# A change to a kernel

A Trainium2 kernel in Tile for eight cores. Each change is traced through the code before it is run; then its result is given, and at the end why.

## The inputs

From the reference program:

~~~python
kernel_name = 'mk_xattn_ffn_d1_seqx_r2_eda8ad'
~~~

The reference program's inputs, by name, type and shape, before any split over the cores:

~~~text
x: bfloat16 [2, 2048, 512]
ctx_1024: bfloat16 [2, 77, 512]
L0_xattn_Wq: bfloat16 [512, 512]
L0_xattn_Wk: bfloat16 [512, 512]
L0_xattn_Wv: bfloat16 [512, 512]
L0_xattn_Wp: bfloat16 [512, 512]
L0_xattn_bp: bfloat16 [512]
L0_xattn_lq1: bfloat16 [16]
L0_xattn_lk1: bfloat16 [16]
L0_xattn_lq2: bfloat16 [16]
L0_xattn_lk2: bfloat16 [16]
L0_xattn_subln_w: bfloat16 [32]
L0_ffn_gate_w: bfloat16 [8, 512]
L0_ffn_w_gate: bfloat16 [8, 2048, 512]
L0_ffn_w_up: bfloat16 [8, 2048, 512]
L0_ffn_w_down: bfloat16 [8, 512, 2048]
~~~

## The kernel

This version passes the check below. Parts that the changes do not touch are left out, as marked.

~~~python
import contextlib
import itertools
import math
import concourse.bass as bass
from concourse.libnrt import PhysicalAddress, get_dma_mask_from_physical, logical_to_physical_core_id
from concourse import mybir
from concourse.kernels.custom_comms.mesh import (
    tile_mesh_allgather_device,
    tile_mesh_alltoall_device,
)
F32 = mybir.dt.float32
BF = mybir.dt.bfloat16
I32 = mybir.dt.int32
I16 = mybir.dt.int16
ALU = mybir.AluOpType
ACTF = mybir.ActivationFunctionType
AX = mybir.AxisListType
PE, DVE, ACTE, POOL, SPE = (getattr(mybir.EngineType, n) for n in ("PE", "DVE", "Activation", "Pool", "SP"))
GROUPS = [list(range(8))]
LAM_INIT = 0.8 - 0.6 * math.exp(-0.3 * 4)
EPS = 1e-5
C8 = ("core_a", "core_b", "hbm")
def input_shard_spec():
    return {
        "x": (None, C8, None),
        "L0_ffn_w_gate": (C8, None, None),
        "L0_ffn_w_up": (C8, None, None),
        "L0_ffn_w_down": (C8, None, None),
    }
def kernel(tc, ins, outs):
    nc = tc.nc
    out = outs[0]
    with (
        tc.sbuf_pool(name="const", bufs=1) as cp,
        tc.sbuf_pool(name="work", bufs=2) as wp,
        tc.sbuf_pool(name="one", bufs=1) as op,
        tc.psum_pool(name="psum", bufs=3) as pp,
    ):
        Kernel(tc, nc, ins, out, cp, wp, op, pp).run()
class Side:
    def __init__(self, *gens):
        self.gens = list(gens)
    def step(self, n=1):
        while n > 0 and self.gens:
            try:
                next(self.gens[0])
                n -= 1
            except StopIteration:
                self.gens.pop(0)
    def drain(self):
        self.step(1 << 30)
def drive(main, side, rate):
    acc = 0.0
    for own in main:
        acc += rate if own is None else own
        n = int(acc)
        acc -= n
        side.step(n)
COLS = (((0, 256), (256, 256)), ((0, 256), (256, 128), (384, 128)))
class Kernel:
    def __init__(self, tc, nc, ins, out, cp, wp, op, pp):
        self.tc, self.nc, self.ins, self.out = tc, nc, ins, out
        self.cp, self.wp, self.op, self.pp = cp, wp, op, pp
    def big(self, dt=F32, n=1024, name="big"):
        return self.pp.tile([128, n], dt, tag="big", bufs=2, name=name)
    def sm(self, dt=F32, name="sm"):
        return self.pp.tile([128, 512], dt, tag="sm", bufs=1, name=name)
    def py(self, dt=F32, name="py"):
        return self.pp.tile([128, 512], dt, tag="py", bufs=1, name=name)
    def rt(self, n=512, dt=F32, name="rt"):
        return self.pp.tile([128, n], dt, tag="rt", bufs=2, name=name)
    def run(self):
# ... lines 73 to 81 left out
            self.start(prep)
        o = self.att_o(0)
        self.emit(prep, self.att_qt_g(1))
        for _ in range(3):
            next(o)
        q = self.att_q(1)
        for _ in range(3):
            next(q)
        with self.tc.issue_after(self.squared):
            self.emit(q)
        for _ in range(3):
            next(o)
        m = self.att_s(1)
        with self.tc.issue_after(self.scaled):
            for _ in range(2):
                next(m)
        self.emit(o)
        n = len(self.nc.cur_bb.bb.instructions)
        self.exchange(0)
        for i in self.nc.cur_bb.bb.instructions[n:]:
            if i.engine == POOL:
                self.tc.add_manual_dep(i, self.keyed.name, mybir.DependencyInfo(
                    mybir.DependencyClass.NoSync, mybir.DependencyReason.DATA), reason="issue order")
        with self.tc.issue_after(self.mid):
            for _ in range(2):
                next(m)
        with self.tc.issue_after(self.split):
            self.emit(m)
        r = self.route(0)
        next(r)
        next(r)
        next(r)
        with self.tc.issue_after(self.count):
            self.emit(self.values(1))
        self.emit(r)
        with self.tc.issue_after(self.valid), self.tc.issue_after(self.signs):
            self.emit(self.att_m_g(1))
        m = self.att_exp(1)
        next(m)
        with self.tc.issue_after(self.ranks):
            for _ in range(3):
                next(m)
        with self.tc.issue_after(self.slots):
            self.emit(m)
        with self.tc.issue_after(self.exped):
            self.nc.scalar.preload_act_table_set("silu_and_others")
        o, f = self.att_o(1), self.ffn(0)
        next(o)
        next(o)
        self.gather_dma(0)
        with self.tc.issue_after(self.fetch):
            self.clear()
        next(f)
        next(f)
        self.emit(o, self.exchange_g(1), self.route(1))
        self.gather_dma(1)
        for _ in range(18):
            next(f)
        for k in range(4):
            with self.tc.issue_after(self.down):
                self.gather(1, (k,))
            next(f)
        self.emit(f)
        f, c = self.ffn(1), itertools.chain(self.combine(0), self.combine(1))
        next(f)
        for _ in range(10):
            next(f)
            next(c)
        self.emit(c, f)
    def emit(self, *gens):
        for g in gens:
            for _ in g:
                pass
    def start(self, prep):
        self.spare = self.rt
        self.consts()
        self.maxima()
        self.warm(10)
        self.emit(self.att_ln(0))
        self.nc.scalar.activation(out=self.gc[:], in_=self.gw[:], func=ACTF.Copy, accum_out=self.gs[:])
        self.selector(1)
        self.ctx_t()
        self.warm(3)
        self.att_qt(0)
        self.front()
        c = self.consts_route()
        next(prep)
        next(c)
        next(prep)
        self.emit(c, self.values(0))
        next(self.exp0)
        next(self.exp0)
        ln = self.att_ln(1)
        self.emit(ln, self.exp0, self.keys_g(1))
    def att_m_g(self, b):
        self.att_m(b)
        yield
    def front(self):
        q, m, k0, k1 = self.att_q(0), self.att_s(0), self.keys_g(0, (0,)), self.keys_g(0, (1,))
        next(k0)
        next(q)
        self.emit(k0)
        next(q)
        next(m)
        self.emit(k1)
        for _ in range(3):
            next(q)
            next(m)
        next(q)
        self.att_m_half(0, 0)
        next(m)
        next(m)
        self.exp0 = self.att_exp(0)
        next(self.exp0)
        next(self.exp0)
        self.att_m_half(0, 1)
    def selector(self, b):
        (self.nc.vector if b == 0 else self.nc.gpsimd).tensor_scalar(
            out=self.kaug[b][96:128, :, :, :].rearrange("p c h k -> p (c h) k")[:, 0:32, :],
            in0=self.ident[96:128, 96:128].unsqueeze(2).broadcast_to([32, 32, 77]),
            scalar1=-1.0, scalar2=None, op0=ALU.mult)
    def ln1_alt(self, b):
        nc, wp, x = self.nc, self.wp, self.xs[b]
        xn = self.xn[b] = wp.tile([128, 2, 512], BF, name="xn")
        sm = wp.tile([128, 2, 2], F32, name="lasm", bufs=1)
        for j in range(2):
            nc.scalar.activation(out=xn[:, j, :], in_=x[:, j, :], func=ACTF.Copy, accum_out=sm[:, 0, j:j + 1])
            yield
        for j in range(2):
            nc.scalar.activation(out=xn[:, j, :], in_=x[:, j, :], func=ACTF.Square, accum_out=sm[:, 1, j:j + 1])
            yield
        nc.gpsimd.tensor_scalar(out=sm[:], in0=sm[:], scalar1=1.0 / 512, scalar2=None, op0=ALU.mult)
        m2 = wp.tile([128, 2], F32, name="lam2", bufs=1)
        nc.gpsimd.tensor_tensor(out=m2[:], in0=sm[:, 0, :], in1=sm[:, 0, :], op=ALU.mult)
        nc.gpsimd.tensor_tensor(out=m2[:], in0=sm[:, 1, :], in1=m2[:], op=ALU.subtract)
        nc.gpsimd.tensor_scalar(out=m2[:], in0=m2[:], scalar1=0.0, scalar2=None, op0=ALU.max)
        yield
        yield
        rs = wp.tile([128, 2], F32, name="lnrs")
        nc.scalar.activation(out=rs[:], in_=m2[:], func=ACTF.Ln, bias=self.epst[:, 0:1])
        nc.scalar.activation(out=rs[:], in_=rs[:], func=ACTF.Exp, scale=-0.5)
        nb = wp.tile([128, 2], F32, name="lanb", bufs=1)
        nc.gpsimd.tensor_tensor(out=nb[:], in0=sm[:, 0, :], in1=rs[:], op=ALU.mult)
        nc.gpsimd.tensor_scalar(out=nb[:], in0=nb[:], scalar1=-1.0, scalar2=None, op0=ALU.mult)
        yield
        yield
        for j in range(2):
            nc.scalar.activation(out=xn[:, j, :], in_=x[:, j, :], func=ACTF.Identity, scale=rs[:, j:j + 1], bias=nb[:, j:j + 1])
            yield
    def warm(self, n, into=None, after=None):
        nc = self.nc
        ps = self.rt() if into is None else into
        for i in range(n):
            if i == 0 and after is not None:
                nc.tensor.matmul(ps[:, 0:after.shape[-1]], lhsT=self.zero[:, 0:128], rhs=after, start=True, stop=True)
            else:
                nc.tensor.matmul(ps[:], lhsT=self.zero[:, 0:128], rhs=self.zero[:], start=True, stop=True)
    def load(self):
        nc, cp, ins = self.nc, self.cp, self.ins
        self.xs = [cp.tile([128, 2, 512], BF, name=f"x{b}") for b in range(2)]
        self.ctx = cp.tile([77, 2, 512], BF, name="ctx")
        wall = self.op.tile([128, 4, 4, 512], BF, name="wall", tag="b16", bufs=3)
        self.wt = {n: wall[:, i, :, :] for i, n in enumerate(["Wq", "Wk", "Wv", "Wp"])}
        def ldx(b):
            nc.sync.dma_start(out=self.xs[b][:], in_=ins["x"][b, :, :].rearrange("(p j) d -> p j d", j=2))
        def ldw(n):
            nc.sync.dma_start_transpose(out=self.wt[n], in_=ins["L0_xattn_" + n][:, :])
        nc.scalar.dma_start(out=self.ctx[:], in_=ins["ctx_1024"].rearrange("b k d -> k b d"))
        self.gw = cp.tile([8, 512], BF, name="gw")
        self.gs = cp.tile([8, 1], F32, name="gs")
        self.gc = self.op.tile([8, 512], F32, name="gc", tag="abc")
        nc.scalar.dma_start(out=self.gw[:], in_=ins["L0_ffn_gate_w"][:, :])
        ldx(0)
        ldw("Wk")
        ldw("Wq")
        ldx(1)
        ldw("Wv")
        self.bp = cp.tile([1, 512], BF, name="bp")
        nc.sync.dma_start(out=self.bp[:], in_=ins["L0_xattn_bp"][:].unsqueeze(0))
        self.lv = cp.tile([1, 4, 16], BF, name="lv")
        for i, n in enumerate(["lq1", "lk1", "lq2", "lk2"]):
            nc.sync.dma_start(out=self.lv[:, i, :], in_=ins["L0_xattn_" + n][:].unsqueeze(0))
        self.sub = cp.tile([1, 32], BF, name="sub")
        nc.sync.dma_start(out=self.sub[:], in_=ins["L0_xattn_subln_w"][:].unsqueeze(0))
        ldw("Wp")
        self.wg = cp.tile([128, 4, 2048], BF, name="wg")
        self.wu = cp.tile([128, 4, 2048], BF, name="wu")
        self.wd = cp.tile([128, 16, 512], BF, name="wd")
# ... lines 270 to 272 left out
        self.agd = [nc.dram_tensor(f"agd{b}", [1024, 1024], BF) for b in range(2)]
        self.dense = [[nc.dram_tensor(f"dense{b}{h}", [2048, w], BF) for h, (_, w) in enumerate(COLS[b])] for b in range(2)]
        self.zero = cp.tile([128, 512], BF, name="zero")
    def consts(self):
        nc, cp = self.nc, self.cp
        nc.vector.memset(self.zero[:], 0.0)
        self.epst = cp.tile([128, 1], F32, name="epst")
        nc.vector.memset(self.epst[:], EPS)
        idf = cp.tile([128, 128], BF, name="idf")
        nc.gpsimd.memset(idf[:], 0.0)
# ... lines 283 to 285 left out
        self.maskk = cp.tile([96, 6], BF, name="maskk")
# ... lines 287 to 291 left out
        self.onesf = cp.tile([1, 128], F32, name="onesf")
        nc.gpsimd.memset(self.onesf[:], 1.0)
        self.vaug = {}
        for b in range(2):
            self.vaug[b] = cp.tile([77, 16, 33], BF, name=f"vaug{b}")
            nc.gpsimd.memset(self.vaug[b][:, :, 32:33], 1.0)
        self.ones = cp.tile([128, 128], BF, name="ones")
        nc.gpsimd.memset(self.ones[:], 1.0)
        self.kaug, self.qaug = [], []
        for b in range(2):
            q = [cp.tile([128, 3, 256], BF, name=f"qaug{b}{h}") for h in range(2)]
            nc.gpsimd.memset(q[1][0:96, 2, :], 0.0)
            self.qaug.append(q)
            k = cp.tile([128, 6, 6, 77], BF, name=f"kaug{b}")
# ... lines 306 to 308 left out
    def maxima(self):
        nc, cp = self.nc, self.cp
        self.mxs = [[cp.tile([128, 2, 32], BF, name=f"mx0{h}") for h in range(2)], [cp.tile([128, 2, 32], BF, name="mx1")] * 2]
        for mx in self.mxs[0]:
            nc.gpsimd.memset(mx[:], 0.0)
    def consts_route(self):
        nc, cp = self.nc, self.cp
        gc = self.gc
        self.ghl = self.op.tile([8, 2, 512], BF, name="ghl", tag="junk")
# ... lines 318 to 322 left out
        self.ones1 = cp.tile([128, 128], BF, name="ones1")
        nc.gpsimd.memset(self.ones1[:], 1.0)
        nc.gpsimd.memset(self.ones1[0:1, :], 0.0)
        self.tri = cp.tile([128, 128], BF, name="tri")
# ... lines 327 to 329 left out
        self.iotap = cp.tile([128, 1], F32, name="iotap")
        nc.gpsimd.iota(self.iotap[:], pattern=[[0, 1]], base=0, channel_multiplier=1,
                       allow_small_or_imprecise_dtypes=True)
        self.iota1 = cp.tile([128, 64], BF, name="iota1")
        nc.gpsimd.iota(self.iota1[:], pattern=[[1, 64]], base=1, channel_multiplier=0,
                       allow_small_or_imprecise_dtypes=True)
        self.k64 = cp.tile([128, 9], F32, name="k64")
        nc.gpsimd.iota(self.k64[:], pattern=[[64, 9]], base=0, channel_multiplier=0,
                       allow_small_or_imprecise_dtypes=True)
        self.mult = cp.tile([128, 3], F32, name="mult")
# ... lines 340 to 342 left out
        for b in range(2):
            v = cp.tile([128, 16, 5], BF, name=f"v5{b}")
# ... lines 345 to 350 left out
    def prep(self):
        nc, cp = self.nc, self.cp
        lp = cp.tile([1, 2, 16], F32, name="lp")
        for i in range(2):
            nc.gpsimd.tensor_tensor(out=lp[:, i, :], in0=self.lv[:, 2 * i, :], in1=self.lv[:, 2 * i + 1, :], op=ALU.mult)
        ls = cp.tile([1, 2], F32, name="ls")
        nc.vector.tensor_reduce(out=ls[:], in_=lp[:], axis=AX.X, op=ALU.add)
        nc.scalar.activation(out=ls[:], in_=ls[:], func=ACTF.Exp)
        onesf = self.onesf
        subr = cp.tile([1, 4, 32], F32, name="subr")
        nc.gpsimd.tensor_scalar(out=subr[:], in0=self.sub[:].unsqueeze(1).broadcast_to([1, 4, 32]),
                                scalar1=1.0 - LAM_INIT, scalar2=None, op0=ALU.mult)
        yield
        nl = cp.tile([1, 1], F32, name="nl")
        nc.gpsimd.tensor_tensor(out=nl[:], in0=ls[:, 1:2], in1=ls[:, 0:1], op=ALU.subtract)
        nc.gpsimd.tensor_scalar(out=nl[:], in0=nl[:], scalar1=-LAM_INIT, scalar2=None, op0=ALU.add)
        yield
        ps = self.sm()
        nc.tensor.matmul(ps[:, 0:1], lhsT=onesf[:], rhs=nl[:], start=True, stop=True)
        nc.tensor.matmul(ps[:, 1:2], lhsT=subr[:].rearrange("a b c -> a (b c)"), rhs=onesf[:, 0:1], start=True, stop=True,
                         skip_group_check=True)
        ns = cp.tile([128, 2], F32, name="ns")
        yield
        nc.vector.tensor_copy(out=ns[:], in_=ps[:, 0:2])
        self.neglam, self.subs = ns[:, 0:1], ns[:, 1:2]
        yield
    def gate_t(self):
        nc = self.nc
        pg = self.big(dt=BF, n=512)
        for d in range(4):
            for i in range(2):
                o = (d * 2 + i) * 8
                nc.tensor.transpose(pg[:, o:o + 8], self.ghl[:, i, d * 128:(d + 1) * 128], self.ident[0:8, 0:8])
        self.gwt = self.cp.tile([128, 8, 8], BF, name="gwt")
        nc.vector.tensor_copy(out=self.gwt[:].rearrange("p a b -> p (a b)"), in_=pg[:, 0:64])
    def ctx_t(self):
        nc, cp = self.nc, self.cp
        ctxt = self.ctxt = cp.tile([128, 4, 2, 77], BF, name="ctxt")
        for b in range(2):
            ps = self.ab(0, BF)
            for d in range(4):
                nc.tensor.transpose(ps[:, d * 80:d * 80 + 77], self.ctx[:, b, d * 128:(d + 1) * 128],
                                    self.ident[0:77, 0:77])
            nc.scalar.copy(out=ctxt[:, :, b, :], in_=ps[:, 0:320].rearrange("p (d k) -> p d k", d=4)[:, :, 0:77])
    def keys(self, b):
        for _ in self.keys_g(b):
            pass
    def keys_g(self, b, gs=(0, 1)):
        nc = self.nc
        for g in gs:
            ps = self.rt()
            w = 128
            for i in range(3):
                c = 3 * g + i
                rows = 96 if c < 5 else 32
                for d in range(4):
                    nc.tensor.matmul(ps[0:rows, i * w:i * w + 77], lhsT=self.wt["Wk"][:, d, c * 96:c * 96 + rows],
                                     rhs=self.ctxt[:, d, b, :], start=d == 0, stop=d == 3, skip_group_check=True)
            pool = g or b
            if pool:
                ks = self.wp.tile([96, 3, 77], BF, name="ks")
                v = ps[:, 0:3 * w].rearrange("p (c k) -> p c k", c=3)[:, :, 0:77]
                for r, cs in ((96, slice(0, 2)), (32, slice(2, 3))) if g else ((96, slice(0, 3)),):
                    nc.scalar.copy(out=ks[0:r, cs, :], in_=v[0:r, cs, :])
            yield
            for i in range(3):
                c = 3 * g + i
                nh = 6 if c < 5 else 2
                rows = nh * 16
                src = ks[0:rows, i, :] if pool else ps[0:rows, i * w:i * w + 77]
                key = (nc.gpsimd if pool else nc.vector).tensor_tensor(
                    out=self.kaug[b][0:rows, c, 0:nh, :], in0=src.unsqueeze(1).broadcast_to([rows, nh, 77]),
                    in1=self.maskk[0:rows, 0:nh].unsqueeze(2).broadcast_to([rows, nh, 77]), op=ALU.mult)
                if pool:
                    self.keyed = key.ins
                else:
                    yield
    def values(self, b):
        nc = self.nc
        v = self.vaug[b]
        ps = self.rt()
        for d in range(4):
            nc.tensor.matmul(ps[0:77, :], lhsT=self.ctxt[:, d, b, :], rhs=self.wt["Wv"][:, d, :], start=d == 0, stop=d == 3)
        yield
        (nc.scalar.copy if b else nc.vector.tensor_copy)(out=v[:, :, 0:32], in_=ps[0:77, :].rearrange("p (h d) -> p h d", d=32))
        yield
    def layernorm(self, src, dst, split=False, dve=False):
        nc, wp = self.nc, self.wp
        mv = wp.tile([128, 2, 2], F32, name="lnmv")
        st = wp.tile([128, 2, 6], F32, name="lnst")
        for j in range(2):
            nc.vector.bn_stats(out=st[:, j, :], in_=src[j])
        for j in range(2):
            nc.vector.bn_aggr(out=mv[:, j, :], in_=st[:, j, :])
        if dve:
            ve = wp.tile([128, 2], F32, name="lnve")
            nc.vector.tensor_scalar(out=ve[:], in0=mv[:, :, 1], scalar1=EPS, scalar2=None, op0=ALU.add)
            rs = self.rsqrt(ve[:], 2)
        else:
            rs = wp.tile([128, 2], F32, name="lnrs")
            nc.scalar.activation(out=rs[:], in_=mv[:, :, 1], func=ACTF.Ln, bias=self.epst[:, 0:1])
            nc.scalar.activation(out=rs[:], in_=rs[:], func=ACTF.Exp, scale=-0.5)
        yield
        if split:
            nb = wp.tile([128, 1], F32, name="lnnb")
            nc.vector.scalar_tensor_tensor(out=nb[:], in0=mv[:, 1, 0:1], scalar=-1.0, in1=rs[:, 1:2], op0=ALU.mult, op1=ALU.mult)
        for j in range(2):
            if split and j:
                nc.scalar.activation(out=dst[j], in_=src[j], func=ACTF.Identity, scale=rs[:, j:j + 1], bias=nb[:, 0:1])
            else:
                nc.vector.tensor_scalar(out=dst[j], in0=src[j], scalar1=mv[:, j, 0:1], scalar2=rs[:, j:j + 1],
                                        op0=ALU.subtract, op1=ALU.mult)
        yield
    def rsqrt(self, x, n):
        nc, wp = self.nc, self.wp
        h = wp.tile([128, n], I32, name=f"rqh{n}", bufs=1)
        nc.vector.tensor_scalar(out=h[:], in0=x.bitcast(I32), scalar1=1, scalar2=None, op0=ALU.logical_shift_right)
        y = wp.tile([128, n], I32, name=f"rqy{n}", bufs=1)
        nc.vector.tensor_scalar(out=y[:], in0=h[:], scalar1=-1.0, scalar2=float(0x5F3759DF), op0=ALU.mult, op1=ALU.add)
        y = y[:].bitcast(F32)
        t = wp.tile([128, n], F32, name=f"rqt{n}", bufs=1)
        for _ in range(2):
            nc.vector.tensor_tensor(out=t[:], in0=y, in1=y, op=ALU.mult)
            nc.vector.scalar_tensor_tensor(out=t[:], in0=t[:], scalar=-0.5, in1=x, op0=ALU.mult, op1=ALU.mult)
            ny = wp.tile([128, n], F32, name=f"rqo{n}")
            nc.vector.scalar_tensor_tensor(out=ny[:], in0=t[:], scalar=1.5, in1=y, op0=ALU.add, op1=ALU.mult)
            y = ny[:]
        return y
    def transpose4(self, src, dst, scale=None, ps=None, act=False):
        nc = self.nc
        if ps is None:
            ps = self.sm(dt=BF)
        for d in range(4):
            nc.tensor.transpose(ps[:, d * 128:(d + 1) * 128], src[:, d * 128:(d + 1) * 128], self.ident[:])
        v = ps[:].rearrange("p (d t) -> p d t", d=4)
        if act:
            nc.scalar.activation(out=dst, in_=v, func=ACTF.Copy, scale=1.0 if scale is None else scale)
        elif scale is None:
            nc.vector.tensor_copy(out=dst, in_=v)
        else:
            nc.vector.tensor_scalar(out=dst, in0=v, scalar1=scale, scalar2=None, op0=ALU.mult)
    def spot(self, b, dt=F32):
        return self.rt(dt=dt) if b else self.big(dt=dt, n=512)
    def ab(self, b, dt=F32):
        self.turn = not self.turn
        return (self.sm if self.turn else self.py)(dt=dt) if b == 0 else self.spare(dt=dt)
    def att_ln(self, b):
        x = self.xs[b]
        xn = self.xn[b] = self.wp.tile([128, 2, 512], BF, name="xn")
        yield from self.layernorm([x[:, j, :] for j in range(2)], [xn[:, j, :] for j in range(2)], dve=b == 1)
    def att_qt(self, b):
        for _ in self.att_qt_g(b):
            pass
    def att_qt_g(self, b):
        xnt = self.xnt[b] = self.wp.tile([128, 4, 256], BF, name="xnt")
        for j in range(2):
            self.transpose4(self.xn[b][:, j, :], xnt[:, :, j * 128:(j + 1) * 128], ps=self.ab(b, BF), act=b == 0 and j == 0)
            yield
    def att_q(self, b):
        nc, qa, xnt = self.nc, self.qaug[b], self.xnt[b]
        for c in range(6):
            rows = 96 if c < 5 else 32
            ps = self.ab(b)
            for d in range(4):
                nc.tensor.matmul(ps[0:rows, 0:256], lhsT=self.wt["Wq"][:, d, c * 96:c * 96 + rows],
                                 rhs=xnt[:, d, :], start=d == 0, stop=d == 3)
            nc.scalar.activation(out=qa[c // 3][0:rows, c % 3, :], in_=ps[0:rows, 0:256], func=ACTF.Copy, scale=0.25)
            yield
    def att_s(self, b):
        nc, qa, ka = self.nc, self.qaug[b], self.kaug[b]
        mxs = self.mxs[b]
        pend = None
        for c in range(6):
            nh = 6 if c < 5 else 2
            n = nh * 77
            rhs = ka[0:96, c, 0:nh, :].rearrange("p h k -> p (h k)")
            if b == 0 or c < 2:
                ps = self.big()
                for j in range(2):
                    nc.tensor.matmul(ps[:, j * 512:j * 512 + n], lhsT=qa[c // 3][0:96, c % 3, j * 128:(j + 1) * 128], rhs=rhs,
                                     start=True, stop=True)
                nc.vector.tensor_reduce(
                    out=mxs[c // 3][:, :, c * 6:c * 6 + nh],
                    in_=ps[:].rearrange("p (a f) -> p a f", a=2)[:, :, 0:n].rearrange("p a (h k) -> p a h k", h=nh),
                    axis=AX.X, op=ALU.max)
                yield
            else:
                for j in range(2):
                    ps = self.spare()
                    nc.tensor.matmul(ps[:, 0:n], lhsT=qa[c // 3][0:96, c % 3, j * 128:(j + 1) * 128], rhs=rhs,
                                     start=True, stop=True)
                    if pend is not None:
                        pend()
                        yield
                    def pend(ps=ps, j=j, c=c, nh=nh, n=n):
                        nc.vector.tensor_reduce(out=mxs[c // 3][:, j, c * 6:c * 6 + nh],
                                                in_=ps[:, 0:n].rearrange("p (h k) -> p h k", h=nh), axis=AX.X, op=ALU.max)
        if pend is not None:
            pend()
            yield
    def att_m(self, b):
        for h in range(2):
            self.att_m_half(b, h)
    def att_m_half(self, b, h):
        nc, qa = self.nc, self.qaug[b]
        pm = self.big(dt=BF) if b == 0 and h else self.ab(b, BF)
        for j in range(2):
            nc.tensor.transpose(pm[96:128, j * 128:(j + 1) * 128], self.mxs[b][h][:, j, :], self.ident[:])
        src = pm[96:128, 0:256].unsqueeze(1).broadcast_to([32, 3, 256])
        if h == b:
            nc.scalar.copy(out=qa[h][96:128, :, :], in_=src)
        else:
            nc.vector.tensor_copy(out=qa[h][96:128, :, :], in_=src)
    def att_exp(self, b):
        nc, qa, ka = self.nc, self.qaug[b], self.kaug[b]
        pt = self.pt[b] = self.op.tile([77, 32, 256], BF, name="pt", tag="b16", bufs=3)
        for g in (0, 4, 1, 5, 2, 6, 3, 7) if b else (0, 1, 4, 5, 2, 6, 3, 7):
            ps = None
            if b == 0 and g == 0:
                halves = [self.sm()[:], self.py()[:]]
            elif g == (2 if b else 1) or b and g == 3:
                halves = [self.rt()[:] for _ in range(2)]
            else:
                ps = self.big()
                halves = [ps[:, 0:512], ps[:, 512:1024]]
            for i in range(4):
                h = 4 * g + i
                c, hh = h // 6, h % 6
                nc.tensor.matmul(halves[i // 2][0:77, (i % 2) * 256:(i % 2 + 1) * 256], lhsT=ka[:, c, hh, :], rhs=qa[c // 3][:, c % 3, :],
                                 start=True, stop=True, skip_group_check=True)
            for h0, p, n in [(4 * g, ps[0:77, :], 4)] if ps is not None else [(4 * g + 2 * i, halves[i][0:77, :], 2) for i in range(2)]:
                self.exped = nc.scalar.activation(out=pt[:, h0:h0 + n, :].rearrange("p a f -> p (a f)"), in_=p, func=ACTF.Exp).ins
            yield
    def att_o(self, b):
        nc, wp, cp = self.nc, self.wp, self.cp
        x, pt = self.xs[b], self.pt[b]
        xn2 = self.xn2[b] = cp.tile([128, 2, 512], BF, name=f"xn2_{b}")
        xn2t = wp.tile([128, 4, 256], BF, name="xn2t", bufs=1)
        atts = [wp.tile([128, 512], BF, name="att") for _ in range(2)]
        un = [(j, half) for half in range(2) for j in range(2)]
        st, sqs = {}, {}
        def pv(n):
            j, half = un[n]
            if half and b == 0:
                ps = self.big()
                parts = [ps[:, 0:512], ps[:, 512:1024]]
                st[n] = [ps[:].rearrange("p (k f) -> p k f", k=2)[:, :, 0:264].rearrange("p k (h a d) -> p k h a d", h=4, a=2)]
            else:
                parts = [self.ab(b)[:] for _ in range(2)]
                st[n] = [p[:, 0:264].rearrange("p (k h a d) -> p k h a d", k=1, h=4, a=2) for p in parts]
            for kk in range(2):
                for hh in range(4):
                    hv = half * 8 + kk * 4 + hh
                    for a in range(2):
                        o = (hh * 2 + a) * 33
                        mm = nc.tensor.matmul(parts[kk][:, o:o + 33], lhsT=pt[:, a * 16 + hv, j * 128:(j + 1) * 128],
                                              rhs=self.vaug[b][:, hv, :], start=True, stop=True, skip_group_check=True)
        def s1(n):
            r2 = wp.tile([128, 2, 4], F32, name="r2")
            cc = wp.tile([128, 2, 4], F32, name="cc")
            u = wp.tile([128, 2, 4, 32], F32, name="u", bufs=4)
            e1 = wp.tile([128, 2, 4], F32, name="e1", bufs=4)
            w = 2 // len(st[n])
            for i, p in enumerate(st[n]):
                ks = slice(i * w, (i + 1) * w)
                nc.vector.reciprocal(out=r2[:, ks], in_=p[:, :, :, 1, 32])
                nc.vector.scalar_tensor_tensor(out=cc[:, ks], in0=p[:, :, :, 0, 32], scalar=self.neglam, in1=r2[:, ks],
                                               op0=ALU.mult, op1=ALU.mult)
                nc.vector.tensor_tensor(out=u[:, ks], in0=p[:, :, :, 1, 0:32],
                                        in1=cc[:, ks].unsqueeze(3).broadcast_to([128, w, 4, 32]), op=ALU.mult)
                nc.vector.tensor_tensor(out=u[:, ks], in0=u[:, ks], in1=p[:, :, :, 0, 0:32], op=ALU.add)
                nc.scalar.activation(out=e1[:, ks], in_=p[:, :, :, 0, 32], func=ACTF.Square, scale=math.sqrt(EPS))
            uf = u[:].rearrange("p k h d -> p (k h) d")
            sq = wp.tile([128, 8, 32], BF, name="sq", bufs=3)
            self.squared = nc.scalar.activation(out=sq[:], in_=uf, func=ACTF.Square).ins
            st[n] = [uf, e1, sq]
            sqs[n] = sq
        def s2(n):
            uf, e1, sq = st[n]
            ms = wp.tile([128, 8], F32, name="ms", bufs=3)
            nc.vector.tensor_reduce(out=ms[:], in_=sq[:], axis=AX.X, op=ALU.add)
            nc.vector.scalar_tensor_tensor(out=ms[:], in0=ms[:], scalar=1.0 / 32, in1=e1[:].rearrange("p k h -> p (k h)"),
                                           op0=ALU.mult, op1=ALU.add)
            if b:
                ms = self.rsqrt(ms[:], 8)
            else:
                nc.scalar.activation(out=ms[:], in_=ms[:], func=ACTF.Ln)
                nc.scalar.activation(out=ms[:], in_=ms[:], func=ACTF.Exp, scale=-0.5)
                ms = ms[:]
            st[n] = [uf, ms]
        attt = [wp.tile([128, 4, 128], BF, name="attt") for _ in range(2)]
        pys, ex = {}, wp.tile([128, 2, 8], F32, name="ex")
        sme = wp.tile([128, 2], F32, name="sme")
        mvs = wp.tile([128, 2, 2], F32, name="lnmv")
        rss, pls, nbs = {}, {}, {}
        xb = wp.tile([128, 2, 512], BF, name="xn")
        def s3(n):
            j, half = un[n]
            uf, ms = st[n]
            t = nc.vector.tensor_tensor(out=atts[j][:, half * 256:(half + 1) * 256].rearrange("p (h d) -> p h d", d=32),
                                        in0=uf, in1=ms.unsqueeze(2).broadcast_to([128, 8, 32]), op=ALU.mult)
            self.scaled = t.ins
        def tr(n):
            j, half = un[n]
            ps = self.rt(dt=BF)
            for i in range(2):
                o = (half * 2 + i) * 128
                nc.tensor.transpose(ps[:, i * 128:(i + 1) * 128], atts[j][:, o:o + 128], self.ident[:])
            nc.scalar.activation(out=attt[j][:, half * 2:half * 2 + 2, :], in_=ps[:, 0:256].rearrange("p (d t) -> p d t", d=2),
                                 func=ACTF.Copy, scale=self.subs)
        def base(j):
            py = pys[j] = self.sm() if j else self.py()
            nc.tensor.matmul(py[:], lhsT=self.ident[:], rhs=x[:, j, :], start=True, stop=False)
            nc.tensor.matmul(py[:], lhsT=self.ones[0:1, :], rhs=self.bp[:], start=False, stop=False)
        def proj(j, half):
            for d in (2 * half, 2 * half + 1):
                nc.tensor.matmul(pys[j][:], lhsT=attt[j][:, d, :], rhs=self.wt["Wp"][:, d, :], start=False, stop=d == 3)
        def stats(j):
            sts = wp.tile([128, 6], F32, name="lnst")
            x2 = self.x2[b][j] = cp.tile([128, 512], F32, name=f"x2_{b}_{j}")
            nc.scalar.copy(out=xb[:, j, :], in_=pys[j][:])
            nc.scalar.copy(out=x2[:], in_=pys[j][:])
            nc.vector.bn_stats(out=sts[:], in_=xb[:, j, :])
            agg = nc.vector.bn_aggr(out=mvs[:, j, :], in_=sts[:])
            if j == 0:
                self.mid = agg.ins
            if b:
                if j:
                    ve = wp.tile([128, 2], F32, name="lnve")
                    nc.vector.tensor_scalar(out=ve[:], in0=mvs[:, :, 1], scalar1=EPS, scalar2=None, op0=ALU.add)
                    both = self.rsqrt(ve[:], 2)
                    rss[0], rss[1], rss[2] = both[:, 0:1], both[:, 1:2], both
                return
            rss[j] = rs = wp.tile([128, 1], F32, name="lnrs1")[:, 0:1]
            nc.scalar.activation(out=rs, in_=mvs[:, j, 1:2], func=ACTF.Ln, bias=self.epst[:, 0:1])
            nc.scalar.activation(out=rs, in_=rs, func=ACTF.Exp, scale=-0.5)
        def logits(j):
            self.transpose4(xb[:, j, :], xn2t[:, :, j * 128:(j + 1) * 128], ps=self.spot(b, BF))
            if b and j:
                pl = pls[0]
            else:
                pl = self.spot(b)
            pls[j] = pl
            o = b * j * 8
            for d in range(4):
                for i in range(2):
                    nc.tensor.matmul(pl[:, o:o + 8], lhsT=xn2t[:, d, j * 128:(j + 1) * 128], rhs=self.gwt[:, d * 2 + i, :],
                                     start=d == 0 and i == 0, stop=d == 3 and i == 1, skip_group_check=True)
            if b and j == 0:
                return
            n = 1 + b
            nm = wp.tile([128, n], F32, name=f"nm{n}")
            nc.vector.tensor_reduce(out=nm[:], in_=pl[:, 0:8 * n].rearrange("p (j e) -> p j e", j=n), axis=AX.X, op=ALU.max)
            nb = wp.tile([128, n], F32, name=f"nmb{n}")
            nc.vector.scalar_tensor_tensor(out=nb[:], in0=nm[:], scalar=-1.0, in1=rss[2] if b else rss[j], op0=ALU.mult, op1=ALU.mult)
            for k in range(2) if b else (j,):
                nbs[k] = nb[:, k:k + 1] if b else nb[:, 0:1]
        def gate(j):
            nc.scalar.activation(out=ex[:, j, :], in_=pls[j][:, b * j * 8:b * j * 8 + 8], func=ACTF.Exp, scale=rss[j], bias=nbs[j],
                                 accum_out=sme[:, j:j + 1])
        def units(n):
            s2(n)
            s3(n)
            tr(n)
# ... lines 715 to 755 left out
        sp = wp.tile([128, 2, 8, 3], BF, name="sp")
        nc.vector.tensor_copy(out=sp[:, :, :, 0], in_=ex[:])
        r1 = wp.tile([128, 2, 8], F32, name="r1")
# ... lines 759 to 765 left out
        af = cp.tile([24, 256], BF, name=f"afft{b}")
# ... lines 767 to 769 left out
        for j in range(2):
            nm = wp.tile([128, 1], F32, name="lnnm")
            nc.vector.scalar_tensor_tensor(out=nm[:], in0=mvs[:, j, 0:1], scalar=-1.0, in1=rss[j], op0=ALU.mult, op1=ALU.mult)
            nc.scalar.activation(out=xn2[:, j, :], in_=self.x2[b][j][:], func=ACTF.Identity, scale=rss[j], bias=nm[:, 0:1])
        yield
    def exchange(self, b):
        tc, cp = self.tc, self.cp
        rows = cp.tile([3, 8, 256], BF, name=f"rows{b}")
        tile_mesh_alltoall_device(tc, rows[:], self.afft[b][:], "R (S s) t -> S s R t", sizes={"s": 3}, replica_groups=GROUPS)
        tile_mesh_allgather_device(tc, self.agd[b][:, :], self.xn2[b][:].rearrange("p j d -> p (j d)"),
                                   "R p f -> S (R p) f", replica_groups=GROUPS)
        self.rows[b] = rows
    def exchange_g(self, b):
        self.exchange(b)
        for _ in range(6):
            yield
    def route(self, b):
        nc, wp, cp = self.nc, self.wp, self.cp
        rows = self.rows[b][:].rearrange("s r t -> s (r t)")
        abc = self.op.tile([128, 2048], F32, name="abc")
        junk = self.op.tile([128, 2, 1024], mybir.dt.int8, name="junk")
        cnts = {}
        if b == 0:
# ... lines 793 to 798 left out
            sg = cnts[1] = wp.tile([128, 1], F32, name="sgn")
            nc.scalar.activation(out=junk[:, 1, :], in_=wide[:], func=ACTF.Sign, scale=-1.0, bias=t, accum_out=sg[:])
            nc.scalar.copy(out=abc[:, 1024:2048], in_=wide[:])
            c2 = wp.tile([128, 2], F32, name="cnt2", bufs=1)
# ... lines 803 to 805 left out
            cnt = cnts[0] = wp.tile([128, 1], F32, name="cnt")
# ... lines 807 to 820 left out
        for k in range(3):
            if b == 0 and k == 0:
                cnt, sg = cnts[0], cnts[1]
            else:
                cnt = wp.tile([128, 1], F32, name="cnt")
                nc.vector.tensor_scalar(out=junk[:, 0, :], in0=abc[:, 0:1024], scalar1=t, scalar2=0.0, op0=ALU.is_ge, op1=ALU.add,
                                        accum_out=cnt[:])
                sg = wp.tile([128, 1], F32, name="sgn")
                self.signs = nc.scalar.activation(out=junk[:, 1, :], in_=abc[:, 1024:2048], func=ACTF.Sign, scale=-1.0, bias=t,
                                                  accum_out=sg[:]).ins
            if k:
                nlo = wp.tile([128, 1], F32, name="lo")
# ... lines 833 to 836 left out
            if k == 1:
                base = wp.tile([128, 1], F32, name="base")
                nc.vector.tensor_tensor(out=base[:], in0=self.mult[:, 2:3], in1=lo[:], op=ALU.add)
                base = base[:, 0:1]
            if k == 2:
                lo1 = wp.tile([128, 1], F32, name="lo1")
                nc.vector.tensor_scalar(out=lo1[:], in0=lo[:], scalar1=2.0 ** -21, scalar2=None, op0=ALU.add)
            yield
            val = wp.tile([128, 1], BF, name="val")
# ... lines 846 to 858 left out
            if k < 2:
                nt = wp.tile([128, 1], F32, name="thr")
                nc.vector.tensor_scalar(out=nt[:], in0=pn[:, 0:1], scalar1=step, scalar2=base, op0=ALU.mult, op1=ALU.add)
                t = nt[:, 0:1]
            if k == 0:
# ... lines 864 to 866 left out
                acol = wp.tile([128, 16], F32, name="acol")
                nc.vector.tensor_reduce(out=acol[:], in_=pcv, axis=AX.X, op=ALU.add)
        ends = []
        for e in (lo, lo1):
            nlo = wp.tile([128, 1], F32, name="lo")
# ... lines 872 to 874 left out
        mask = wp.tile([128, 2, 16], BF, name="mask")
# ... lines 876 to 879 left out
        inc = wp.tile([128, 32], F32, name="inc")
        nc.vector.tensor_tensor_scan(out=inc[:], data0=self.ones[:, 0:32], data1=mask, initial=0.0,
                                     op0=ALU.mult, op1=ALU.add)
        ee = wp.tile([128, 32], BF, name="ee")
# ... lines 884 to 888 left out
        q2 = wp.tile([128, 32], F32, name="q2")
        nc.vector.tensor_tensor(out=q2[:], in0=pq[:, 0:32], in1=mask, op=ALU.mult)
        q = wp.tile([128, 16], F32, name="q")
        nc.vector.tensor_tensor(out=q[:], in0=q2[:, 0:16], in1=q2[:, 16:32], op=ALU.add)
        ge = wp.tile([128, 16, 9], BF, name="ge")
        nc.vector.tensor_tensor(out=ge[:], in0=q[:].unsqueeze(2).broadcast_to([128, 16, 9]),
                                in1=self.k64[:].unsqueeze(1).broadcast_to([128, 16, 9]), op=ALU.is_gt)
        ohk = wp.tile([128, 16, 8], BF, name="ohk")
        nc.vector.tensor_tensor(out=ohk[:], in0=ge[:, :, 0:8], in1=ge[:, :, 1:9], op=ALU.subtract)
        ks = wp.tile([128, 16], F32, name="ksum")
        nc.vector.tensor_reduce(out=ks[:], in_=ge[:, :, 1:8], axis=AX.X, op=ALU.add)
        r = wp.tile([128, 16], F32, name="rr")
        nc.vector.scalar_tensor_tensor(out=r[:], in0=ks[:], scalar=-64.0, in1=q[:], op0=ALU.mult, op1=ALU.add)
        vk = wp.tile([128, 16, 8, 5], BF, name="vk")
        ohs = wp.tile([128, 16, 64], BF, name="oh", bufs=1)
# ... lines 904 to 918 left out
        self.idx[b] = cp.tile([128, 4], I32, name=f"idx{b}")
        self.gt[b] = cp.tile([128, 4], F32, name=f"gt{b}")
# ... lines 921 to 924 left out
    def gather_dma(self, b):
        nc = self.nc
        src = self.agd[b][:, :].rearrange("m (j d) -> (m j) d", j=2)
        self.xint[b] = self.op.tile([128, 4, 512], BF, name="xint", bufs=2)
        self.xin = []
        for k in range(4):
            xin = self.wp.tile([128, 512], BF, name="xin", bufs=4)
            self.fetch = nc.gpsimd.indirect_dma_start(out=xin[:], out_offset=None, in_=src,
                                         in_offset=bass.IndirectOffsetOnAxis(ap=self.idx[b][:, k:k + 1], axis=0))
            self.xin.append(xin)
        self.fetch = self.fetch.ins
    def gather(self, b, ks=range(4), act=False):
        for k in ks:
            self.transpose4(self.xin[k], self.xint[b][:, :, k * 128:(k + 1) * 128], ps=self.ab(b, BF), act=act)
    def clear(self):
        for b in range(2):
            for h, (_, w) in enumerate(COLS[b]):
                self.nc.gpsimd.dma_start(
                    out=self.dense[b][h][:, :].rearrange("(p g e) d -> p g (e d)", p=128, e=512 // w),
                    in_=self.zero[:].unsqueeze(1).broadcast_to([128, w // 32, 512]))
    def ffn(self, b):
        nc, wp = self.nc, self.wp
        ht = self.op.tile([128, 16, 512], BF, name="ht", tag="b16", bufs=3)
        def up(ps, i, t0, t1):
            for w, o in ((self.wg, 0), (self.wu, 512)):
                for d in range(4):
                    nc.tensor.matmul(ps[:, o + t0:o + t1], lhsT=w[:, d, i * 128:(i + 1) * 128], rhs=self.xint[b][:, d, t0:t1],
                                     start=d == 0, stop=d == 3, skip_group_check=b == 0)
        first = []
# ... lines 954 to 959 left out
        for i in range(16):
# ... lines 961 to 965 left out
            sg = wp.tile([128, 512], BF, name="sg", bufs=2)
            nc.scalar.activation(out=sg[:], in_=ps[:, 0:512], func=ACTF.Silu)
            self.act = nc.vector.tensor_tensor(out=ht[:, i, :], in0=ps[:, 512:1024], in1=sg[:], op=ALU.mult).ins
            yield
        if b == 0:
            rcv, ev = (self.op.tile([128, 2, 8, 512], BF, name=n, tag="b16", bufs=3)[:] for n in ("rcv", "ev"))
# ... lines 972 to 974 left out
        before = []
        with contextlib.ExitStack() as stack:
            for n, (c0, w) in enumerate(COLS[b]):
                scat = []
                for k in range(4):
# ... lines 980 to 984 left out
                    if n == 1:
                        y = wp.tile([128, 512], BF, name="ywide", tag="xin", bufs=4)
                    else:
                        y = wp.tile([128, 256], BF, name="y", bufs=4)
                    nc.scalar.activation(out=y[:, 0:w], in_=ps[:, 0:w], func=ACTF.Copy, scale=self.gt[b][:, k:k + 1])
                    sc = nc.gpsimd.indirect_dma_start(out=self.dense[b][n][:, :],
                                                      out_offset=bass.IndirectOffsetOnAxis(ap=self.idx[b][:, k:k + 1], axis=0),
# ... lines 992 to 995 left out
                    for i in before:
                        self.tc.add_manual_dep(sc.ins, i.name, mybir.DependencyInfo(
                            mybir.DependencyClass.NoSync, mybir.DependencyReason.DATA), reason="issue order")
                    if b and n and k == 1:
                        if n == 1:
                            self.cc = stack.enter_context(self.tc.collective(replica_groups=GROUPS, shared_outs=[rcv, ev], sems=5))
# ... lines 1002 to 1007 left out
            if b == 1:
                o = self.op.tile([128, 512], BF, name="o", bufs=2)
                self.last_sums(0, o)
                self.collect(0, o, self.swap)
                o = self.op.tile([128, 512], BF, name="olast", tag="xint", bufs=2)
# ... lines 1013 to 1016 left out
    def landing(self, n):
        c0, w = COLS[1][n]
        return self.rcv[1][:, 16 * c0:16 * (c0 + w)].rearrange("p (r f) -> p r f", r=8)
    def result(self, h):
        return self.ev[1][:, h * 4096:(h + 1) * 4096].rearrange("p (r f) -> p r f", r=8)
    def swap(self, n):
        cc, dst = self.cc, self.landing(n)
        src = self.dense[1][n][:, :].rearrange("(m j) d -> m (j d)", j=2)
        inc = cc.remote_dma_broadcast_einops(dst, src, remote_sem=cc.sems[n], rearrange="R (S p) f -> S p R f")
        trigger = self.nc.cur_bb.bb.instructions[-1]
        self.inc = inc
        if n < 2:
            self.arrived(n)
        return trigger
    def arrived(self, n):
        self.cc.wait_inc(self.cc.sems[n], self.inc, acquire=[self.landing(n)])
    def last_sums(self, n, out):
        nc, rcv = self.nc, self.landing(n)
        c0, w = COLS[1][n]
        h, q = c0 // 256, c0 % 256
        ps = self.rt()
        for r in range(8):
            nc.tensor.matmul(ps[:, 0:2 * w], lhsT=self.ident[:], rhs=rcv[:, r, :], start=r == 0, stop=r == 7)
        for j in range(2):
            nc.vector.tensor_tensor(out=out[:, j * 256 + q:j * 256 + q + w], in0=ps[:, j * w:(j + 1) * w],
                                    in1=self.x2[1][j][:, c0:c0 + w], op=ALU.add)
        if q + w == 256:
            nc.scalar.copy(out=self.result(h)[:, 0, :], in_=out[:])
# ... lines 1045 to 1061 left out
    def store(self, b, hf, ev):
        dst = self.out[b, :, hf * 256:(hf + 1) * 256].rearrange("(r p j) d -> p r j d", r=8, p=128)
        for j in range(2):
            (self.nc.scalar if j and b else self.nc.sync).dma_start(out=dst[:, :, j, :], in_=ev[:, :, j * 256:(j + 1) * 256])
    def a2a(self, b, hf):
        tc, rcv = self.tc, self.rcv[b][:, hf, :, :]
        tile_mesh_alltoall_device(tc, rcv, self.dense[b][hf][:, :].rearrange("(m j) d -> m (j d)", j=2),
                                  "R (S p) f -> S p R f", replica_groups=GROUPS)
    def combine(self, hf):
        nc, rcv, ev = self.nc, self.rcv[0][:, hf, :, :], self.ev[0][:, hf, :, :]
        acc = self.op.tile([128, 512], F32, name="acc", tag="abc")
        o = self.op.tile([128, 512], BF, name="o", bufs=2)
# ... lines 1074 to 1084 left out
~~~

## The check

Each version is built for the chip and then run in the instruction-level simulator with its race detector on. The run must end, and the outputs must be finite and agree with the reference within bounds. A version can fail by a data race, a semaphore race, a deadlock, NaN or inf, wrong values, a read of memory that it has not written, or a refusal by the build. The simulator fills memory that was never written with NaN and refuses most reads of bytes that still belong to an earlier tile. Tile gives a tile its slot at its first write; tiles of one tag take their slots in the order in which the code first writes them, while other ready work may be reordered; a deadlock over slots is found when the kernel is built.

## Change 1, to the kernel above

~~~diff
--- before.py
+++ after.py
@@ -168,11 +168,12 @@
         next(prep)
         next(c)
         next(prep)
-        self.emit(c, self.values(0))
+        self.emit(c)
+        ln = self.att_ln(1)
+        next(ln)
         next(self.exp0)
         next(self.exp0)
-        ln = self.att_ln(1)
-        self.emit(ln, self.exp0, self.keys_g(1))
+        self.emit(self.values(0), ln, self.exp0, self.keys_g(1))
     def att_m_g(self, b):
         self.att_m(b)
         yield
@@ -443,6 +444,7 @@
         for j in range(2):
             nc.vector.bn_aggr(out=mv[:, j, :], in_=st[:, j, :])
         if dve:
+            yield
             ve = wp.tile([128, 2], F32, name="lnve")
             nc.vector.tensor_scalar(out=ve[:], in0=mv[:, :, 1], scalar1=EPS, scalar2=None, op0=ALU.add)
             rs = self.rsqrt(ve[:], 2)
@@ -619,7 +621,12 @@
                 nc.vector.tensor_tensor(out=u[:, ks], in0=p[:, :, :, 1, 0:32],
                                         in1=cc[:, ks].unsqueeze(3).broadcast_to([128, w, 4, 32]), op=ALU.mult)
                 nc.vector.tensor_tensor(out=u[:, ks], in0=u[:, ks], in1=p[:, :, :, 0, 0:32], op=ALU.add)
-                nc.scalar.activation(out=e1[:, ks], in_=p[:, :, :, 0, 32], func=ACTF.Square, scale=math.sqrt(EPS))
+                if b == 0 and n < 2:
+                    nc.vector.tensor_copy(out=e1[:, ks], in_=p[:, :, :, 0, 32])
+                    src = e1[:, ks]
+                else:
+                    src = p[:, :, :, 0, 32]
+                nc.scalar.activation(out=e1[:, ks], in_=src, func=ACTF.Square, scale=math.sqrt(EPS))
             uf = u[:].rearrange("p k h d -> p (k h) d")
             sq = wp.tile([128, 8, 32], BF, name="sq", bufs=3)
             self.squared = nc.scalar.activation(out=sq[:], in_=uf, func=ACTF.Square).ins
~~~

### Trace

1. The hunks in diff order.
   - Hunk 1 (`start`): `values(0)` moves from before the third and fourth steps of `exp0` to after them. `att_ln(1)` is created earlier and advanced one step ahead of those `exp0` steps. Touches PSUM tags `rt` and `big`, and SBUF tags `xn`, `lnmv`, `lnst`, `lnve`, `rqh2`, `rqy2`, `rqt2`, `rqo2`, and `vaug0`.
   - Hunk 2 (`layernorm`): a `yield` under `if dve:` between the `bn_aggr` pair and `ve`.
   - Hunk 3 (`s1` in `att_o`): for `b == 0 and n < 2`, a VectorE copy PSUM→`e1`, then the ScalarE Square reads `e1` in place. Touches `e1` (4 bufs, [128,2,4] F32) and the `sm`/`py` tiles.

2. Generator counts. `layernorm` with `dve` now has three yields: after the statistics, after `rsqrt`, after the normalise. Is the caller counting steps? `att_ln` calls `layernorm` with `dve=b == 1`. `att_ln(0)` is driven by `self.emit(self.att_ln(0))` and does not take the new yield. `att_ln(1)` gets `next(ln)` and then full exhaustion in `self.emit(self.values(0), ln, ...)`. No printed caller advances it by a fixed number, so no instruction is dropped. Lines 73 to 81 of `run` are left out, but `ln` is a local of `start`, so nothing there can step it.

3. `exp0` counts. `att_exp(0)` walks `(0, 1, 4, 5, 2, 6, 3, 7)`. `front` takes g=0 (`sm`, `py`) and g=1 (two `rt`). `start` takes g=4 and g=5 (one `big` each), and the final `emit` takes 2, 6, 3, 7, all `big`. Both versions produce the same eight groups, and `pt` is fully written before `att_o(0)` is created in `run`.

4. The `rt` order. Before: exp g=1 takes two, `values(0)` takes one, `keys_g(1)` takes two. After: exp g=1 two, g=4 and g=5 none, `values(0)` one, the rest of `exp0` none, `keys_g(1)` two. The sequence of `rt` first writes is the same. The `values(0)` matmuls wait for an exp activation of g=1 to release a bank. That activation needs only matmuls issued earlier, and g=4/5 in between take `big`. Could g=4 or g=5 wait for `values(0)`? They read `ka` and `qa` only, never `vaug`, so no cycle can form. `consts_route` is partly left out, but it is emitted fully before these in both versions, so its place relative to `values(0)` is unchanged.

5. The `big` order. `att_s(0)` and `att_m_half(0, 1)` come first, then whatever `prep` and `c` take, then g=4, 5, 2, 6, 3, 7. `values` takes no `big` and `att_ln(1)` takes no PSUM at all. The order is unchanged.

6. `vaug0`. Who reads it, and could that now precede its write? The reader is `rhs=self.vaug[b][:, hv, :]` in `pv`, called from `att_o(0)`, which `run` creates after `self.start(prep)`. `values(0)` is exhausted inside `start`, and writes columns 0:32 with `nc.vector.tensor_copy`. Column 32 comes from the `memset` in `consts`. Program order is still write then read, so Tile draws the dependency. Its inputs `ctxt` and `Wv` were ready in program order before either position.

7. The earlier `next(ln)`. It reads `x[:, j, :]` of `xs[1]`, loaded by `ldx(1)` in `load`. If `load` had not been traced first, `self.xs[b]` would fail, but `att_ln(0)` uses the same list earlier in `start`. `bn_stats` writes `st`, and `bn_aggr` writes all of `mv[:, j, :]` for both j. A VectorE wait on the x1 transfer holds up later VectorE work; can that transfer wait on VectorE? It is a plain load into a `const` tile with one buffer and no earlier owner, so no.

8. Slots across the new yield. `lnmv` (2 bufs): `att_ln(0)`, `att_ln(1)`, then `mvs` of `att_o(0)`. Between `next(ln)` and the end of `ln`, the code traces exp g=4/5 and `values(0)`, which take no `lnmv`, `lnst` or `xn`. Order is preserved, and `mvs` takes the slot that `att_ln(0)` released. `lnve` and the single-buffer `rqh2`, `rqy2`, `rqt2` are first written by `att_ln(1)` in either version. The `xn` tile gets its slot at its first write in the normalise, still second, ahead of `xb` of `att_o(0)`. `self.xn[1]` is set before `att_qt_g(1)` runs in `run`. `mv` is a Python local preserved across the yield, so the later `mv[:, :, 1]` is the same tile.

9. Hunk 3 shapes. `un = [(0,0),(1,0),(0,1),(1,1)]`, so n=0 and n=1 have half=0, and `pv` takes the `else` branch: two `ab(0)` tiles, k=1. Then `w = 2 // 2 = 1`; i=0 gives `ks` 0:1, i=1 gives 1:2. `p[:, :, :, 0, 32]` is [128,1,4] and `e1[:, ks]` is [128,1,4]. They match. For n=2, 3 one view of k=2 is used and the old ScalarE read of PSUM remains.

10. Operand legality. `nc.vector.tensor_copy(out=e1[:, ks], in_=p[...])` has one PSUM input in fp32 and an SBUF output. The Trainium skill on PSUM allows VectorE at most one tensor input from PSUM and reads of any dtype, so the copy is within the rules. The Square then has SBUF input and output, both fp32. Its output covers exactly its input bytes, one element at a time on a single-stream engine. Is a 2-port overlap hazard relevant? That concerns VectorE operands shifted against each other; here the instruction is on ScalarE with identical patterns.

11. Ordering of the in-place pair. VectorE writes `e1[:, ks]`, then ScalarE reads and writes it. Both go through the tile `e1`, so Tile records RAW and WAW and emits the wait. The i=1 copy writes other columns of the same tile. `s2` reads `e1` on VectorE after the Square, again a tracked dependency.

12. PSUM release and banks. For n<2 the `sm`/`py` banks now have VectorE as their only reader in `s1`. Their next tenant's matmul waits on that reader through the tile release. No ScalarE access to those banks remains there, so there is less cross-engine traffic on one bank.

13. `e1` slots. It has 4 bufs: att_o(0) takes n=0..3 and att_o(1) reuses them after the matching `s2`. First writes for n=0, 1 come from VectorE, for n=2, 3 from ScalarE; code order is still 0, 1, 2, 3. With four slots nothing in `att_o(0)` waits for another.

14. Edges from `issue_after`. `self.squared` is still the ScalarE Square of `u`, set after the `e1` Squares. `att_q(1)` queued behind it uses `rt`, `wt` and `xnt`. Could the new copy depend on something queued behind `squared`? It needs only the PV matmuls, which the neighbouring `reciprocal` needs already. `self.keyed` is still last set by `keys_g(1)` g=1, the last generator of the final `emit` in `start`. Lines 715 to 755 are left out, but the sequence of `pv`/`s1`/`s2` calls is not touched by the diff.

15. Values. The copy is fp32 to fp32, so it passes the same denominator to Square with `scale=math.sqrt(EPS)`. The result `EPS * d^2` is the same number. The moved `att_ln(1)` and `values(0)` compute the same expressions.

16. Weighing. The hunks reorder independent work without changing any PSUM or SBUF tag's first-write order, and insert one exact copy. The riskiest new access is the ScalarE read of `e1[:, ks]` just after the VectorE write. `nc.vector.tensor_copy(out=e1[:, ks], ...)` names the same tile and the same slice before it, which closes it. What remains is a schedule effect hidden in left-out lines. The forecast is that the version passes.

Verdict before the run: it passes the check (chance of passing: 95 in 100).

### Result

The version passed the check.

## Why change 1 passed

A near version was refused by the build:

~~~text
AssertionError: scalar_tensor_tensor: in0 and in1 cannot both be in PSUM; an instruction reads at most one non-scalar input from PSUM (copy one to SBUF first)
~~~

From that version to this one:

~~~diff
--- before.py
+++ after.py
@@ -623,8 +623,9 @@
                 nc.vector.tensor_tensor(out=u[:, ks], in0=u[:, ks], in1=p[:, :, :, 0, 0:32], op=ALU.add)
                 if b == 0 and n < 2:
-                    nc.vector.scalar_tensor_tensor(out=e1[:, ks], in0=p[:, :, :, 0, 32], scalar=EPS, in1=p[:, :, :, 0, 32],
-                                                   op0=ALU.mult, op1=ALU.mult)
+                    nc.vector.tensor_copy(out=e1[:, ks], in_=p[:, :, :, 0, 32])
+                    src = e1[:, ks]
                 else:
-                    nc.scalar.activation(out=e1[:, ks], in_=p[:, :, :, 0, 32], func=ACTF.Square, scale=math.sqrt(EPS))
+                    src = p[:, :, :, 0, 32]
+                nc.scalar.activation(out=e1[:, ks], in_=src, func=ACTF.Square, scale=math.sqrt(EPS))
             uf = u[:].rearrange("p k h d -> p (k h) d")
             sq = wp.tile([128, 8, 32], BF, name="sq", bufs=3)
~~~

The easiest place to break was the new VectorE work in `s1`, whose source still lies in PSUM: for n < 2 at b == 0, `p` is a view of an `sm` or `py` tile.

The rule that decides is in the message and also in the Trainium skill's PSUM page: a VectorE instruction reads at most one non-scalar input from PSUM. The near version squared the denominator in one instruction by giving `p[:, :, :, 0, 32]` as both `in0` and `in1` of `scalar_tensor_tensor`. The build refused exactly that, although both operands name the same bytes.

This version keeps within the rule with `nc.vector.tensor_copy(out=e1[:, ks], in_=p[:, :, :, 0, 32])`, which has one PSUM input. The square is left to ScalarE, reading `src = e1[:, ks]` from SBUF. Both instructions name the same tile and slice, so Tile orders the write before the in-place read. The fp32 copy is exact, so `scale=math.sqrt(EPS)` still gives EPS times the square.

The other hunks hold because `att_ln(1)` takes no PSUM tile, `values(0)` keeps its place in the `rt` order, and `ln` is exhausted despite its extra `yield`.

On a chip (not run), the Trainium skill says the second PSUM input reads as zeros with no error.

The trace in hindsight. The forecast was right. Step 10 decided it: one PSUM input on the copy, SBUF operands on the Square. Step 11 closed the ordering of the in-place pair.

Step 5 says `values` "takes no `big`"; its tile is `self.rt()`, so this holds. Recounted: `att_exp(0)` yields eight times, two taken in `front`, two in `start`, four in the last `emit`. `ln` now yields three times, one taken early. `un` gives half 0 for n = 0 and 1, so `w` is 1.



Steps 2, 4 and 14 touched left-out lines: 73 to 81, `consts_route` and 715 to 755. The pass settles the remaining doubt of a hidden schedule effect for the simulator only.

To carry over. When squaring or combining a PSUM value on VectorE, count the non-scalar PSUM inputs per instruction, the same bytes twice included. Where one is copied to SBUF first, check that the consumer reads the very slice the copy wrote.
